# A change to a kernel

A Trainium2 kernel in raw Bass. Each change is traced through the code before it is run; then its result is given, and at the end why.

## The inputs

From the reference program:

~~~python
kernel_name = 'mk_flamingo_gated_d1_seqx_r8_243b42'
~~~

The reference program's inputs, by name, type and shape:

~~~text
x: float32 [8, 128, 512]
ctx_4096: float32 [8, 128, 512]
g_xattn: float32 [1]
g_ffn: float32 [1]
L0_xattn_Wq: float32 [512, 512]
L0_xattn_bq: float32 [512]
L0_xattn_Wk: float32 [512, 128]
L0_xattn_bk: float32 [128]
L0_xattn_Wv: float32 [512, 128]
L0_xattn_bv: float32 [128]
L0_xattn_Wo: float32 [512, 512]
L0_xattn_bo: float32 [512]
L0_ffn_w1: float32 [1792, 512]
L0_ffn_w1_scale: float32 [14, 4]
L0_ffn_w3: float32 [1792, 512]
L0_ffn_w3_scale: float32 [14, 4]
L0_ffn_w2: float32 [512, 1792]
L0_ffn_w2_scale: float32 [4, 14]
~~~

## The kernel

This version passes the check below.

~~~python
from contextlib import ExitStack
import concourse.bass as bass
from concourse import mybir
F32 = mybir.dt.float32
F32R = mybir.dt.float32r
F16 = mybir.dt.float16
BF16 = mybir.dt.bfloat16
ALU = mybir.AluOpType
ACT = mybir.ActivationFunctionType
AX = mybir.AxisListType
P = 128
NBATCH = 8
DM = 512
KB = DM // P
HEADS = 32
KVH = 8
GJ = HEADS // KVH
DH = DM // HEADS
KVD = KVH * DH
PAIRS = KVH // 2
ROWS = 96
VC = 3 * DH + 1
FF = 1792
NCH = FF // P
HALVES = 2
HT = NBATCH // HALVES
TOK = HT * P
W13 = 2 * KB * P
CW = W13 + DM
NSC = CW // P
CHUNKS = HALVES * NCH
NEARLY = 3
NE, NL = 4, 4
EPS = 1e-5
SCALE = DH ** -0.5
KV0, Q0, O0 = 0, KB * 2 * KVD, KB * 2 * KVD + KB * DM
PW = O0 + KB * DM
BQ, BK, BO = 0, DM, DM + 2 * KVD
GATE, SC = BO + DM, BO + DM + 2
SMALL = SC + NCH * NSC
def build(nc, x, ctxt, wproj, small, wff, out):
    with ExitStack() as ctx:
        def sb(name, shape, dt=F32):
            return ctx.enter_context(nc.sbuf_tensor(name, shape, dt))
        def sem(name):
            return ctx.enter_context(nc.semaphore(name))
        def need(eng, s, n):
            if isinstance(n, int) and n <= 0:
                return
            eng.wait_ge(s, n)
        def r32(ap):
            return ap.bitcast(F32)
        X = sb("X", [P, NBATCH, DM])
        x2H = sb("x2H", [P, KB, NBATCH * P], F32R)
        x2L = sb("x2L", [P, KB, NBATCH * P], F32R)
        smallrow = sb("smallrow", [P, SMALL])
        tg = sb("tg", [P, 2])
        w13H = sb("w13H", [P, 2, W13], F32R)
        w13L = sb("w13L", [P, 2, W13], F32R)
        ps = ctx.enter_context(nc.psum_tensor("ps", [P, 8, 512], F32))
        W0, W1, W2, PVB = (ps[:, 4 + i, :] for i in range(4))
        att = ctx.enter_context(ExitStack())
        def sa(name, shape, dt=F32):
            return att.enter_context(nc.sbuf_tensor(name, shape, dt))
        raw = sa("raw", [P, PW])
        WpH = sa("WpH", [P, PW], F32R)
        WpL = sa("WpL", [P, PW], F32R)
        ident = sa("ident", [P, P])
        neghalf = sa("neghalf", [P, 1])
        sel = sa("sel", [P, 2, P])
        one2 = sa("one2", [P, P])
        ones = sa("ones", [P, P], F32R)
        brow = sa("brow", [P, GATE], F32R)
        ct = sa("ct", [P, DM])
        ctH = sa("ctH", [P, DM], F32R)
        ctL = sa("ctL", [P, DM], F32R)
        st1, mv1, ve1, rs1 = sa("st1", [P, 6]), sa("mv1", [P, 2]), sa("ve1", [P, 1]), sa("rs1", [P, 1])
        st2, mv2, ve2, rs2 = sa("st2", [P, 6]), sa("mv2", [P, 2]), sa("ve2", [P, 1]), sa("rs2", [P, 1])
        xn = sa("xn", [P, DM])
        xTH = sa("xTH", [P, DM], F32R)
        xTL = sa("xTL", [P, DM], F32R)
        Qtok = sa("Qtok", [P, PAIRS * GJ, 3, 32], F32R)
        Ktok = sa("Ktok", [P, PAIRS, 2, 3, 2, DH], F32R)
        Qst = sa("Qst", [P, PAIRS, GJ * P], F32R)
        Kst = sa("Kst", [P, PAIRS, 2, P], F32R)
        mx = sa("mx", [P, PAIRS, GJ, 2])
        Mtok = sa("Mtok", [P, PAIRS, GJ, 2, 2])
        vres = sa("vres", [P, KVH, DH])
        Vp = sa("Vp", [P, NBATCH, KVH, VC + 1], BF16)
        E = sa("E", [P, NE, GJ * P])
        PH = sa("PH", [P, KVH, GJ * P], F16)
        PL = sa("PL", [P, NL, GJ * P], F16)
        rden = sa("rden", [P, HEADS])
        on = sa("on", [P, HEADS, DH])
        aTH = sa("aTH", [P, DM], F32R)
        aTL = sa("aTL", [P, DM], F32R)
        x2n = sa("x2n", [P, DM])
        att.close()
        wres = sb("wres", [P, NCH, CW])
        w2H = sb("w2H", [P, 2, DM], F32R)
        w2L = sb("w2L", [P, 2, DM], F32R)
        T = sb("T", [P, 2, TOK])
        A = sb("A", [P, 2, TOK])
        hf = sb("hf", [P, 2, TOK])
        hH = sb("hH", [P, 2, TOK], F32R)
        hL = sb("hL", [P, 2, TOK], F32R)
        small_in, wkv_in, wq_in, wo_in = sem("small_in"), sem("wkv_in"), sem("wq_in"), sem("wo_in")
        x_in, xres_in, ct_in = sem("x_in"), sem("xres_in"), sem("ct_in")
        wff_in = [sem(f"wff_in{c}") for c in range(NCH)]
        consts = sem("consts")
        zeros = sem("zeros")
        selrows = sem("selrows")
        tanhg = sem("tanhg")
        browH_ok, brow_ok = sem("browH_ok"), sem("brow_ok")
        wpH_ok, wpL_ok, woL_ok = sem("wpH_ok"), sem("wpL_ok"), sem("woL_ok")
        stats1, mean1, ve1_ok, rs1_ok, xn_ok = (sem(n) for n in ("stats1", "mean1", "ve1_ok", "rs1_ok", "xn_ok"))
        stats2, mean2, ve2_ok, rs2_ok, x2n_ok = (sem(n) for n in ("stats2", "mean2", "ve2_ok", "rs2_ok", "x2n_ok"))
        ctH_ok, ctL_ok = sem("ctH_ok"), sem("ctL_ok")
        xT_ps, xTH_ok, xTL_ok = sem("xT_ps"), sem("xTH_ok"), sem("xTL_ok")
        kv_ps, q_ps = sem("kv_ps"), sem("q_ps")
        qtokH, qtokL, ktokH, ktokL = sem("qtokH"), sem("qtokL"), sem("ktokH"), sem("ktokL")
        v1_ok, r1_ok, v2_ok, v3_ok = sem("v1_ok"), sem("r1_ok"), sem("v2_ok"), sem("v3_ok")
        kst_ps, kst_ok, qst_ps, qst_ok = sem("kst_ps"), sem("kst_ok"), sem("qst_ps"), sem("qst_ok")
        s_ps, max_ok, mH_ok, mL_ok = sem("s_ps"), sem("max_ok"), sem("mH_ok"), sem("mL_ok")
        mT_ps, mrows = sem("mT_ps"), sem("mrows")
        st_ps, exp_ok, pL_ok = sem("st_ps"), sem("exp_ok"), sem("pL_ok")
        pv_ps, pv_read, on_ok = sem("pv_ps"), sem("pv_read"), sem("on_ok")
        aT_ps, aTH_ok, aTL_ok = sem("aT_ps"), sem("aTH_ok"), sem("aTL_ok")
        o_ps, x2_ok, xcopy_ok = sem("o_ps"), sem("x2_ok"), sem("xcopy_ok")
        x2T_ps, x2H_ok, x2L_ok = sem("x2T_ps"), sem("x2H_ok"), sem("x2L_ok")
        scaled = sem("scaled")
        w13H_ok, w13L_ok, w2H_ok, w2L_ok = sem("w13H_ok"), sem("w13L_ok"), sem("w2H_ok"), sem("w2L_ok")
        g_ps, u_ps, t_ok, a_ok, h_ok, hH_ok, hL_ok = (sem(n) for n in ("g_ps", "u_ps", "t_ok", "a_ok", "h_ok", "hH_ok", "hL_ok"))
        y_used = sem("y_used")
        y_ps, fin_ok, out_done = sem("y_ps"), sem("fin_ok"), sem("out_done")
        block = ctx.enter_context(nc.Block())
        def first(i):
            return isinstance(i, int) and i == -2
        def attention(eng, step):
            for i in (-2, -1, 0):
                step(i, i + 2, i + 1 if i > -2 else None, i if i > -1 else None, None)
            with eng.Fori(1, NBATCH - 2) as i:
                step(i, i + 2, i + 1, i, i - 1)
            for i in (NBATCH - 2, NBATCH - 1, NBATCH):
                step(i, None, i + 1 if i < NBATCH - 1 else None, i if i < NBATCH else None, i - 1)
        def feed_forward(eng, ffn):
            for h in range(HALVES):
                c0 = h * NCH
                ffn(h, c0, 0, 0, 1)
                ffn(h, c0 + 1, 1, 1, 2)
                with eng.Fori(1, NCH // 2 - 1) as p:
                    ffn(h, c0 + 2 * p, 2 * p, 0, 2 * p + 1)
                    ffn(h, c0 + 2 * p + 1, 2 * p + 1, 1, 2 * p + 2)
                ffn(h, c0 + NCH - 2, NCH - 2, 0, NCH - 1)
                ffn(h, c0 + NCH - 1, NCH - 1, 1, 0 if h < HALVES - 1 else None)
        @block.sync
        def _(sp):
            sp.dma_start(xn[:], x[0]).then_inc(x_in, 16)
            sp.dma_start(smallrow[:], small.broadcast_to([P, SMALL])).then_inc(small_in, 16)
            sp.dma_start(raw[:, Q0:O0], wproj[:, Q0:O0]).then_inc(wq_in, 16)
            sp.dma_start(raw[:, O0:PW], wproj[:, O0:PW]).then_inc(wo_in, 16)
            sp.wait_ge(xT_ps, 1)
            sp.dma_start(xn[:], x[1]).then_inc(x_in, 16)
            sp.wait_ge(ctL_ok, 1)
            sp.dma_start(ct[:], ctxt[1]).then_inc(ct_in, 16)
            sp.dma_start(X[:], x.rearrange("b p n -> p b n")).then_inc(xres_in, 16)
            with sp.Fori(2, NBATCH) as b:
                sp.wait_ge(ctL_ok, b)
                sp.dma_start(ct[:], ctxt[b]).then_inc(ct_in, 16)
                sp.wait_ge(xT_ps, b)
                sp.dma_start(xn[:], x[b]).then_inc(x_in, 16)
            sp.wait_ge(wpL_ok, 2)
            sp.wait_ge(woL_ok, 1)
            for c in range(NCH):
                if c == NEARLY:
                    sp.wait_ge(x2L_ok, NBATCH)
                sp.dma_start(wres[:, c, :], wff[c]).then_inc(wff_in[c], 16)
            with sp.Fori(0, NBATCH) as t:
                sp.wait_ge(fin_ok, t + 1)
                sp.dma_start(out[t], X[:, t, :]).then_inc(out_done, 16)
            sp.wait_ge(out_done, 16 * NBATCH)
        @block.gpsimd
        def _(pool):
            pool.memset(neghalf[:], -0.5).then_inc(consts, 1)
            pool.memset(ident[:], 0.0).then_inc(consts, 1)
            pool.memset(one2[:], 0.0).then_inc(consts, 1)
            pool.memset(sel[:], 1.0).then_inc(consts, 1)
            pool.wait_ge(consts, 4)
            pool.affine_select(out=ident[:], in_=ident[:], compare_op=ALU.not_equal, fill=1.0, base=0,
                               pattern=[[-1, P]], channel_multiplier=1).then_inc(consts, 1)
            pool.affine_select(out=one2[:], in_=one2[:], compare_op=ALU.not_equal, fill=1.0, base=0,
                               pattern=[[0, P]], channel_multiplier=1).then_inc(consts, 1)
            pool.affine_select(out=sel[:], in_=sel[:], compare_op=ALU.is_ge, fill=0.0, base=-ROWS,
                               pattern=[[-2, 2], [0, P]], channel_multiplier=1).then_inc(consts, 1)
            pool.wait_ge(consts, 7)
            pool.affine_select(out=one2[:], in_=one2[:], compare_op=ALU.not_equal, fill=1.0, base=-32,
                               pattern=[[0, P]], channel_multiplier=1).then_inc(consts, 1)
            pool.affine_select(out=sel[:], in_=sel[:], compare_op=ALU.is_ge, fill=0.0, base=ROWS + 1,
                               pattern=[[2, 2], [0, P]], channel_multiplier=-1).then_inc(consts, 1)
            def step(i, a, f, b, l):
                def low(g):
                    pool.wait_ge(exp_ok, 2 * (8 * b + g + 1))
                    need(pool, pv_ps, 8 * b + g - NL + 1)
                    pool.tensor_tensor(PL[:, g % NL, :], E[:, g % NE, :], PH[:, g, :], ALU.subtract).then_inc(pL_ok, 1)
                if b is not None:
                    low(0)
                if a is not None:
                    need(pool, xn_ok, a)
                    pool.wait_ge(ve1_ok, a + 1)
                    pool.tensor_tensor(rs1[:], ve1[:], neghalf[:], ALU.pow).then_inc(rs1_ok, 1)
                if b is not None:
                    low(1)
                if a is not None:
                    pool.wait_ge(ctH_ok, a + 1)
                    need(pool, kv_ps, a)
                    pool.tensor_tensor(ctL[:], ct[:], r32(ctH[:]), ALU.subtract).then_inc(ctL_ok, 1)
                if first(i):
                    pool.memset(Vp[:, :, :, 3 * DH:VC], 1.0).then_inc(consts, 1)
                    pool.wait_ge(wpH_ok, 3)
                    pool.tensor_tensor(WpL[:, O0:PW], raw[:, O0:PW], r32(WpH[:, O0:PW]), ALU.subtract).then_inc(woL_ok, 1)
                if b is not None:
                    for g in range(2, 5):
                        low(g)
                if l is not None:
                    need(pool, x2n_ok, l)
                    pool.wait_ge(ve2_ok, l + 1)
                    pool.tensor_tensor(rs2[:], ve2[:], neghalf[:], ALU.pow).then_inc(rs2_ok, 1)
                if b is not None:
                    for g in range(5, KVH):
                        low(g)
            attention(pool, step)
            for c in range(NCH):
                w = wres[:, c, :].rearrange("p (a n) -> p a n", n=P)
                s = smallrow[:, SC + c * NSC:SC + (c + 1) * NSC].unsqueeze(2).broadcast_to([P, NSC, P])
                pool.wait_ge(wff_in[c], 16)
                pool.tensor_tensor(w, w, s, ALU.mult).then_inc(scaled, 1)
        @block.scalar
        def _(act):
            act.dma_start(ct[:], ctxt[0]).then_inc(ct_in, 16)
            act.dma_start(raw[:, KV0:Q0], wproj[:, KV0:Q0]).then_inc(wkv_in, 16)
            def weights_high(s, c0, c1):
                act.wait_ge(s, 16)
                act.activation(WpH[:, c0:c1], raw[:, c0:c1], ACT.Copy).then_inc(wpH_ok, 1)
            def step(i, a, f, b, l):
                def exps(g):
                    act.wait_ge(st_ps, 8 * b + g + 1)
                    need(act, pL_ok, 8 * b + g - NE + 1)
                    act.activation(E[:, g % NE, :], ps[:, g % 2, :], ACT.Exp, scale=SCALE).then_inc(exp_ok, 1)
                    need(act, pv_ps, 8 * b + g - KVH + 1)
                    act.activation(PH[:, g, :], ps[:, g % 2, :], ACT.Exp, scale=SCALE).then_inc(exp_ok, 1)
                def stack(h):
                    act.wait_ge(kst_ps, 4 * f + h + 1)
                    act.activation(Kst[0:ROWS, h, :, :], W0[0:ROWS, 0:2 * P].rearrange("p (g k) -> p g k", g=2),
                                   ACT.Copy).then_inc(kst_ok, 1)
                    act.wait_ge(qst_ps, 4 * f + h + 1)
                    act.activation(Qst[0:ROWS, h, :], W1[0:ROWS, :], ACT.Copy).then_inc(qst_ok, 1)
                def max_rows(n, h):
                    act.wait_ge(mT_ps, 4 * n + h + 1)
                    act.activation(Qst[ROWS:ROWS + 4, h, :], (W1 if h == 1 else W0)[0:4, :], ACT.Copy).then_inc(mrows, 1)
                if b is not None:
                    exps(0)
                if f is not None:
                    stack(0)
                if b is not None:
                    exps(1)
                if a is not None:
                    act.wait_ge(ct_in, 16 * (a + 1))
                    need(act, kv_ps, a)
                    act.activation(ctH[:], ct[:], ACT.Copy).then_inc(ctH_ok, 1)
                if b is not None:
                    max_rows(b, 2)
                if first(i):
                    weights_high(wkv_in, KV0, Q0)
                    act.wait_ge(small_in, 16)
                    act.activation(tg[:], smallrow[:, GATE:GATE + 2], ACT.Tanh).then_inc(tanhg, 1)
                    act.activation(brow[:], smallrow[:, 0:GATE], ACT.Copy).then_inc(browH_ok, 1)
                    weights_high(wq_in, Q0, O0)
                if l is not None:
                    act.wait_ge(aT_ps, l + 1)
                    need(act, o_ps, l)
                    act.activation(aTH[:], W1, ACT.Copy).then_inc(aTH_ok, 1)
                if b is not None:
                    exps(2)
                if f is not None:
                    stack(1)
                if b is not None:
                    exps(3)
                    max_rows(b, 3)
                if a is not None:
                    act.wait_ge(xT_ps, a + 1)
                    need(act, q_ps, a)
                    act.activation(xTH[:], W1, ACT.Copy).then_inc(xTH_ok, 1)
                if b is not None:
                    exps(4)
                if f is not None:
                    stack(2)
                if b is not None:
                    exps(5)
                if f is not None:
                    max_rows(f, 0)
                if b is not None:
                    exps(6)
                if f is not None:
                    stack(3)
                if b is not None:
                    exps(7)
                if l is not None:
                    act.wait_ge(x2T_ps, l + 1)
                    act.activation(x2H[:, :, bass.ds(l * P, P)], W1.rearrange("p (k n) -> p k n", k=KB),
                                   ACT.Copy).then_inc(x2H_ok, 1)
                if a is not None:
                    act.wait_ge(q_ps, a + 1)
                    need(act, qst_ps, 4 * a)
                    need(act, qtokL, a)
                    act.activation(Qtok[:, :, 0:3:2, :], W2.rearrange("p (a d) -> p a d", d=32)
                                   .unsqueeze(2).broadcast_to([P, PAIRS * GJ, 2, 32]), ACT.Copy).then_inc(qtokH, 1)
                    act.wait_ge(kv_ps, a + 1)
                    need(act, ktokL, 2 * a)
                    for gg in range(2):
                        act.activation(Ktok[:, :, gg, 0:2, gg, :],
                                       W0[:, 0:KVD].rearrange("p (a g d) -> p a g d", a=PAIRS, g=2)[:, :, gg, :]
                                       .unsqueeze(2).broadcast_to([P, PAIRS, 2, DH]), ACT.Copy).then_inc(ktokH, 1)
                if f is not None:
                    max_rows(f, 1)
                if first(i):
                    weights_high(wo_in, O0, PW)
            attention(act, step)
            def ffn(h, c, n, s, ahead):
                if ahead is not None:
                    split13(c + 1, ahead, 1 - s)
                act.wait_ge(g_ps, c + 1)
                need(act, a_ok, c - 1)
                act.activation(T[:, s, :], (W0, W2)[s], ACT.Tanh, scale=0.5).then_inc(t_ok, 1)
                need(act, y_used, c - 1 - h)
                act.activation(w2H[:, s, :], wres[:, n, W13:CW], ACT.Copy).then_inc(w2H_ok, 1)
                act.wait_ge(h_ok, c + 1)
                act.activation(hH[:, s, :], hf[:, s, :], ACT.Copy).then_inc(hH_ok, 1)
            def split13(c, n, s):
                act.wait_ge(scaled, n + 1)
                need(act, u_ps, c - 1)
                act.activation(w13H[:, s, :], wres[:, n, 0:W13], ACT.Copy).then_inc(w13H_ok, 1)
            split13(0, 0, 0)
            feed_forward(act, ffn)
        @block.vector
        def _(dve):
            dve.memset(r32(Ktok[:]), 0.0).then_inc(zeros, 1)
            dve.memset(r32(Qst[ROWS:P, :, :]), 0.0).then_inc(zeros, 1)
            def weights_low(n, c0, c1):
                dve.wait_ge(wpH_ok, n)
                dve.tensor_tensor(WpL[:, c0:c1], raw[:, c0:c1], r32(WpH[:, c0:c1]), ALU.subtract).then_inc(wpL_ok, 1)
            def step(i, a, f, b, l):
                def pv_sum(b, q):
                    n = 4 * b + q
                    dve.wait_ge(pv_ps, 8 * b + 2 * q + 2)
                    if q == 0:
                        need(dve, aT_ps, b)
                    v = PVB[:, 0:8 * VC].rearrange("p (h c) -> p h c", c=VC)
                    o = on[:, 8 * q:8 * q + 8, :]
                    r = rden[:, 8 * q:8 * q + 8]
                    dve.tensor_reduce(o, v[:, :, 0:3 * DH].rearrange("p h (t d) -> p h d t", t=3), AX.X, ALU.add).then_inc(pv_read, 1)
                    dve.reciprocal(r, v[:, :, 3 * DH]).then_inc(pv_read, 1)
                    dve.wait_ge(pv_read, 2 * n + 2)
                    dve.tensor_tensor(o, o, r.unsqueeze(2).broadcast_to([P, 8, DH]), ALU.mult).then_inc(on_ok, 1)
                def maxima(f, h):
                    dve.wait_ge(s_ps, 4 * f + h + 1)
                    dve.tensor_reduce(mx[:, h, :, :], ps[:, 2:4, :].rearrange("p b (j g k) -> p (b j) g k", j=2, g=2),
                                      AX.X, ALU.max).then_inc(max_ok, 1)
                    dve.wait_ge(max_ok, 4 * f + h + 1)
                    need(dve, mT_ps, 4 * (f - 1) + h + 1)
                    dve.tensor_scalar(Mtok[:, h, :, :, 0].bitcast(F32R), mx[:, h, :, :], -1.0, None, ALU.mult).then_inc(mH_ok, 1)
                    dve.wait_ge(mH_ok, 4 * f + h + 1)
                    dve.scalar_tensor_tensor(out=Mtok[:, h, :, :, 1], in0=mx[:, h, :, :], scalar=-1.0,
                                             in1=Mtok[:, h, :, :, 0], op0=ALU.mult, op1=ALU.subtract).then_inc(mL_ok, 1)
                if a is not None:
                    dve.wait_ge(x_in, 16 * (a + 1))
                    dve.bn_stats(st1[:], xn[:]).then_inc(stats1, 1)
                    dve.wait_ge(stats1, a + 1)
                if b is not None:
                    maxima(b, 3)
                if a is not None:
                    dve.bn_aggr(mv1[:], st1[:]).then_inc(mean1, 1)
                    dve.wait_ge(mean1, a + 1)
                    dve.tensor_scalar(ve1[:], mv1[:, 1:2], EPS, None, ALU.add).then_inc(ve1_ok, 1)
                if first(i):
                    dve.wait_ge(consts, 9)
                    dve.tensor_copy(ones[:], one2[:]).then_inc(selrows, 1)
                    dve.wait_ge(browH_ok, 1)
                    dve.tensor_tensor(brow[32:64, :], smallrow[32:64, 0:GATE], r32(brow[32:64, :]),
                                      ALU.subtract).then_inc(brow_ok, 1)
                    weights_low(1, KV0, Q0)
                if l is not None:
                    pv_sum(l, 3)
                if a is not None:
                    dve.wait_ge(rs1_ok, a + 1)
                    dve.tensor_scalar(xn[:], xn[:], mv1[:, 0:1], rs1[:, 0:1], ALU.subtract, ALU.mult).then_inc(xn_ok, 1)
                if first(i):
                    dve.tensor_copy(Kst[ROWS:P, :, :, :], sel[ROWS:P, :, :].unsqueeze(1)
                                    .broadcast_to([P - ROWS, PAIRS, 2, P])).then_inc(selrows, 1)
                    weights_low(2, Q0, O0)
                if f is not None:
                    maxima(f, 0)
                if l is not None:
                    dve.wait_ge(aTH_ok, l + 1)
                    dve.tensor_tensor(aTL[:], W1, r32(aTH[:]), ALU.subtract).then_inc(aTL_ok, 1)
                if b is not None:
                    pv_sum(b, 0)
                if a is not None:
                    dve.wait_ge(xTH_ok, a + 1)
                    dve.tensor_tensor(xTL[:], W1, r32(xTH[:]), ALU.subtract).then_inc(xTL_ok, 1)
                if l is not None:
                    dve.wait_ge(o_ps, l + 1)
                    if isinstance(l, int) and l == 0:
                        dve.wait_ge(xres_in, 16)
                    need(dve, x2T_ps, l)
                    dve.scalar_tensor_tensor(out=x2n[:], in0=W2, scalar=tg[:, 0:1], in1=X[:, l, :],
                                             op0=ALU.mult, op1=ALU.add).then_inc(x2_ok, 1)
                    dve.wait_ge(x2_ok, l + 1)
                    dve.bn_stats(st2[:], x2n[:]).then_inc(stats2, 1)
                    dve.tensor_copy(X[:, l, :], x2n[:]).then_inc(xcopy_ok, 1)
                    dve.wait_ge(stats2, l + 1)
                if f is not None:
                    maxima(f, 1)
                if l is not None:
                    dve.bn_aggr(mv2[:], st2[:]).then_inc(mean2, 1)
                    dve.wait_ge(mean2, l + 1)
                    dve.tensor_scalar(ve2[:], mv2[:, 1:2], EPS, None, ALU.add).then_inc(ve2_ok, 1)
                if b is not None:
                    pv_sum(b, 1)
                if l is not None:
                    dve.wait_ge(rs2_ok, l + 1)
                    dve.wait_ge(xcopy_ok, l + 1)
                    dve.tensor_scalar(x2n[:], x2n[:], mv2[:, 0:1], rs2[:, 0:1], ALU.subtract, ALU.mult).then_inc(x2n_ok, 1)
                if f is not None:
                    maxima(f, 2)
                if b is not None:
                    pv_sum(b, 2)
                if l is not None:
                    dve.wait_ge(x2H_ok, l + 1)
                    dve.tensor_tensor(x2L[:, :, bass.ds(l * P, P)], W1.rearrange("p (k n) -> p k n", k=KB),
                                      r32(x2H[:, :, bass.ds(l * P, P)]), ALU.subtract).then_inc(x2L_ok, 1)
                if a is not None:
                    dve.wait_ge(qtokH, a + 1)
                    dve.tensor_tensor(Qtok[:, :, 1, :], W2.rearrange("p (a d) -> p a d", d=32),
                                      r32(Qtok[:, :, 0, :]), ALU.subtract).then_inc(qtokL, 1)
                    dve.wait_ge(ktokH, 2 * a + 2)
                    for gg in range(2):
                        dve.tensor_tensor(Ktok[:, :, gg, 2, gg, :],
                                          W0[:, 0:KVD].rearrange("p (a g d) -> p a g d", a=PAIRS, g=2)[:, :, gg, :],
                                          r32(Ktok[:, :, gg, 0, gg, :]), ALU.subtract).then_inc(ktokL, 1)
                    v = W0[:, KVD:2 * KVD].rearrange("p (g d) -> p g d", g=KVH)
                    vp = Vp[:, a, :, :]
                    dve.tensor_copy(vp[:, :, 0:DH], v).then_inc(v1_ok, 1)
                    dve.wait_ge(v1_ok, a + 1)
                    dve.tensor_tensor(vres[:], v, vp[:, :, 0:DH], ALU.subtract).then_inc(r1_ok, 1)
                    dve.wait_ge(r1_ok, a + 1)
                    dve.tensor_copy(vp[:, :, DH:2 * DH], vres[:]).then_inc(v2_ok, 1)
                    dve.wait_ge(v2_ok, a + 1)
                    dve.tensor_tensor(vp[:, :, 2 * DH:3 * DH], vres[:], vp[:, :, DH:2 * DH], ALU.subtract).then_inc(v3_ok, 1)
            attention(dve, step)
            def split13(c, n, s):
                dve.wait_ge(w13H_ok, c + 1)
                dve.tensor_tensor(w13L[:, s, :], wres[:, n, 0:W13], r32(w13H[:, s, :]), ALU.subtract).then_inc(w13L_ok, 1)
            def final(h):
                for t in range(HT):
                    n = h * HT + t
                    dve.wait_ge(y_ps, n + 1)
                    dve.scalar_tensor_tensor(out=X[:, n, :], in0=ps[:, t, :], scalar=tg[:, 1:2], in1=X[:, n, :],
                                             op0=ALU.mult, op1=ALU.add).then_inc(fin_ok, 1)
            def ffn(h, c, n, s, ahead):
                if ahead is not None:
                    split13(c + 1, ahead, 1 - s)
                if isinstance(c, int) and c == NCH:
                    final(0)
                dve.wait_ge(t_ok, c + 1)
                need(dve, h_ok, c - 1)
                dve.scalar_tensor_tensor(out=A[:, s, :], in0=T[:, s, :], scalar=1.0, in1=(W0, W2)[s],
                                         op0=ALU.add, op1=ALU.mult).then_inc(a_ok, 1)
                dve.wait_ge(u_ps, c + 1)
                dve.wait_ge(a_ok, c + 1)
                need(dve, hL_ok, c - 1)
                dve.scalar_tensor_tensor(out=hf[:, s, :], in0=A[:, s, :], scalar=0.5, in1=(W1, PVB)[s],
                                         op0=ALU.mult, op1=ALU.mult).then_inc(h_ok, 1)
                dve.wait_ge(w2H_ok, c + 1)
                dve.tensor_tensor(w2L[:, s, :], wres[:, n, W13:CW], r32(w2H[:, s, :]), ALU.subtract).then_inc(w2L_ok, 1)
                dve.wait_ge(hH_ok, c + 1)
                dve.tensor_tensor(hL[:, s, :], hf[:, s, :], r32(hH[:, s, :]), ALU.subtract).then_inc(hL_ok, 1)
            split13(0, 0, 0)
            feed_forward(dve, ffn)
            final(1)
        @block.tensor
        def _(pe):
            def three(out_ap, aH, aL, bH, bL, start, stop):
                pe.matmul(out_ap, aH, bH, start=start, stop=False)
                pe.matmul(out_ap, aH, bL, start=False, stop=False)
                return pe.matmul(out_ap, aL, bH, start=False, stop=stop)
            def turn(out_ap, in_ap):
                return pe.matmul(out_ap, in_ap, ident[:], start=True, stop=True, is_transpose=True)
            def project(bank, width, H, L, w0, bias):
                pe.matmul(bank[:, 0:width], ones[:], brow[:, bias:bias + width], start=True, stop=False)
                for k in range(KB):
                    c = slice(w0 + k * width, w0 + (k + 1) * width)
                    m = three(bank[:, 0:width], H[:, k * P:(k + 1) * P], L[:, k * P:(k + 1) * P],
                              WpH[:, c], WpL[:, c], False, k == KB - 1)
                return m
            def step(i, a, f, b, l):
                def scores_t(g):
                    pe.wait_ge(mrows, 4 * b + g // 2 + 1)
                    need(pe, exp_ok, 2 * (8 * b + g - 1))
                    pe.matmul(ps[:, g % 2, :], Kst[:, g // 2, g % 2, :], Qst[:, g // 2, :],
                              start=True, stop=True).then_inc(st_ps, 1)
                def values(b, g):
                    pe.wait_ge(pL_ok, 8 * b + g + 1)
                    if g % 2 == 0:
                        need(pe, pv_read, 2 * (4 * b + g // 2))
                    for j in range(GJ):
                        h = (g % 2) * GJ + j
                        o = PVB[:, h * VC:(h + 1) * VC]
                        v = Vp[:, b, g, 0:VC]
                        pe.matmul(o, PH[:, g, j * P:(j + 1) * P], v, start=True, stop=False)
                        m = pe.matmul(o, PL[:, g % NL, j * P:(j + 1) * P], v, start=False, stop=True)
                    m.then_inc(pv_ps, 1)
                def stack_k(h):
                    for gg in range(2):
                        m = turn(W0[0:ROWS, gg * P:(gg + 1) * P],
                                 r32(Ktok[:, h, gg, :, :, :].rearrange("p t g d -> p (t g d)")))
                    m.then_inc(kst_ps, 1)
                def stack_q(h):
                    for j in range(GJ):
                        m = turn(W1[0:ROWS, j * P:(j + 1) * P],
                                 r32(Qtok[:, h * GJ + j, :, :].rearrange("p t d -> p (t d)")))
                    m.then_inc(qst_ps, 1)
                def scores(f, h):
                    pe.wait_ge(kst_ok, 4 * f + h + 1)
                    pe.wait_ge(qst_ok, 4 * f + h + 1)
                    need(pe, max_ok, 4 * f + h)
                    for j in range(GJ):
                        m = pe.matmul(ps[:, 2 + j // 2, (j % 2) * 2 * P:(j % 2 + 1) * 2 * P],
                                      Qst[0:ROWS, h, j * P:(j + 1) * P], Kst[0:ROWS, h, :, :], start=True, stop=True)
                    m.then_inc(s_ps, 1)
                def rows_max(n, h, bank):
                    pe.wait_ge(mL_ok, 4 * n + h + 1)
                    for j in range(GJ):
                        m = turn(bank[0:4, j * P:(j + 1) * P], Mtok[:, h, j, :, :].rearrange("p g t -> p (g t)"))
                    m.then_inc(mT_ps, 1)
                if b is not None:
                    scores_t(0)
                    scores(b, 3)
                    scores_t(1)
                if f is not None:
                    pe.wait_ge(ktokL, 2 * f + 2)
                    pe.wait_ge(r1_ok, f + 1)
                    stack_k(0)
                    pe.wait_ge(qtokL, f + 1)
                    if b is not None:
                        pe.wait_ge(mrows, 4 * b + 2)
                    else:
                        pe.wait_ge(xTL_ok, 1)
                    stack_q(0)
                if l is not None:
                    values(l, 6)
                    values(l, 7)
                if b is not None:
                    if f is not None:
                        pe.wait_ge(kst_ok, 4 * f + 1)
                    rows_max(b, 2, W0)
                if b is not None:
                    scores_t(2)
                    scores_t(3)
                if f is not None:
                    scores(f, 0)
                if l is not None:
                    pe.wait_ge(on_ok, 4 * l + 4)
                    if f is not None:
                        pe.wait_ge(qst_ok, 4 * f + 1)
                    elif b is not None:
                        pe.wait_ge(mrows, 4 * b + 2)
                    else:
                        pe.wait_ge(x2L_ok, l)
                    for k in range(KB):
                        m = turn(W1[:, k * P:(k + 1) * P], on[:, k * 8:(k + 1) * 8, :].rearrange("p h d -> p (h d)"))
                    m.then_inc(aT_ps, 1)
                if b is not None:
                    pe.wait_ge(v3_ok, b + 1)
                    values(b, 0)
                    values(b, 1)
                if f is not None:
                    if b is not None:
                        pe.wait_ge(mrows, 4 * b + 3)
                    else:
                        pe.wait_ge(kst_ok, 4 * f + 1)
                    stack_k(1)
                    if l is not None:
                        pe.wait_ge(aTL_ok, l + 1)
                    else:
                        pe.wait_ge(qst_ok, 4 * f + 1)
                    stack_q(1)
                if l is not None:
                    pe.wait_ge(aTL_ok, l + 1)
                    pe.wait_ge(woL_ok, 1)
                    project(W2, DM, aTH, aTL, O0, BO).then_inc(o_ps, 1)
                if b is not None:
                    if f is not None:
                        pe.wait_ge(kst_ok, 4 * f + 2)
                    else:
                        pe.wait_ge(mrows, 4 * b + 3)
                    rows_max(b, 3, W0)
                if a is not None:
                    pe.wait_ge(xn_ok, a + 1)
                    if f is not None:
                        pe.wait_ge(qst_ok, 4 * f + 2)
                    for k in range(KB):
                        m = turn(W1[:, k * P:(k + 1) * P], xn[:, k * P:(k + 1) * P])
                    m.then_inc(xT_ps, 1)
                if b is not None:
                    scores_t(4)
                    scores_t(5)
                if f is not None:
                    scores(f, 1)
                if b is not None:
                    values(b, 2)
                    values(b, 3)
                if f is not None:
                    if b is not None:
                        pe.wait_ge(mrows, 4 * b + 4)
                    else:
                        pe.wait_ge(kst_ok, 4 * f + 2)
                    stack_k(2)
                    if a is not None:
                        pe.wait_ge(xTL_ok, a + 1)
                    else:
                        pe.wait_ge(qst_ok, 4 * f + 2)
                    stack_q(2)
                if a is not None:
                    pe.wait_ge(xTL_ok, a + 1)
                    if first(i):
                        pe.wait_ge(selrows, 1)
                        pe.wait_ge(brow_ok, 1)
                        pe.wait_ge(wpL_ok, 2)
                    if l is not None:
                        pe.wait_ge(x2_ok, l + 1)
                    project(W2, DM, xTH, xTL, Q0, BQ).then_inc(q_ps, 1)
                if f is not None:
                    pe.wait_ge(kst_ok, 4 * f + 3)
                    rows_max(f, 0, W0)
                if b is not None:
                    scores_t(6)
                    scores_t(7)
                if f is not None:
                    scores(f, 2)
                if b is not None:
                    values(b, 4)
                    values(b, 5)
                if f is not None:
                    pe.wait_ge(mrows, 4 * f + 1)
                    stack_k(3)
                    pe.wait_ge(qst_ok, 4 * f + 3)
                    stack_q(3)
                if a is not None:
                    pe.wait_ge(ctL_ok, a + 1)
                    if f is not None:
                        pe.wait_ge(kst_ok, 4 * f + 4)
                    project(W0, 2 * KVD, ctH, ctL, KV0, BK).then_inc(kv_ps, 1)
                if l is not None:
                    pe.wait_ge(x2n_ok, l + 1)
                    if f is not None:
                        pe.wait_ge(qst_ok, 4 * f + 4)
                    for k in range(KB):
                        m = turn(W1[:, k * P:(k + 1) * P], x2n[:, k * P:(k + 1) * P])
                    m.then_inc(x2T_ps, 1)
                if f is not None:
                    if l is not None:
                        pe.wait_ge(x2L_ok, l + 1)
                    else:
                        pe.wait_ge(qst_ok, 4 * f + 4)
                    rows_max(f, 1, W1)
            pe.wait_ge(consts, 9)
            pe.wait_ge(zeros, 2)
            attention(pe, step)
            def gu(c, s, h):
                pe.wait_ge(w13L_ok, c + 1)
                need(pe, h_ok, c - 1)
                for m0, bank, done in ((0, (W0, W2)[s], g_ps), (KB, (W1, PVB)[s], u_ps)):
                    for k in range(KB):
                        w = slice((m0 + k) * P, (m0 + k + 1) * P)
                        t = slice(h * TOK, (h + 1) * TOK)
                        m = three(bank, w13H[:, s, w], w13L[:, s, w], x2H[:, k, t], x2L[:, k, t], k == 0, k == KB - 1)
                    m.then_inc(done, 1)
            def y(c, s, start, stop):
                pe.wait_ge(hL_ok, c + 1)
                pe.wait_ge(w2L_ok, c + 1)
                for t in range(HT):
                    w = slice(t * P, (t + 1) * P)
                    m = three(ps[:, t, :], hH[:, s, w], hL[:, s, w], w2H[:, s, :], w2L[:, s, :], start, stop)
                    if stop:
                        m.then_inc(y_ps, 1)
                if not stop:
                    m.then_inc(y_used, 1)
            pe.wait_ge(x2L_ok, NBATCH)
            for h in range(HALVES):
                c = h * NCH
                gu(c, 0, h)
                if h:
                    y(c - 1, 1, False, True)
                gu(c + 1, 1, h)
                if h:
                    pe.wait_ge(fin_ok, h * HT)
                y(c, 0, True, False)
                with pe.Fori(1, NCH // 2) as p:
                    gu(c + 2 * p, 0, h)
                    y(c + 2 * p - 1, 1, False, False)
                    gu(c + 2 * p + 1, 1, h)
                    y(c + 2 * p, 0, False, False)
            y(CHUNKS - 1, 1, False, True)
def kernel(**inputs):
    import numpy as np
    import concourse.bacc as bacc
    from concourse.bass_utils import run_bass_kernel_spmd
    f = {k: np.asarray(v) for k, v in inputs.items()}
    ctxt = f["ctx_4096"].reshape(NBATCH, P, KB, P).transpose(0, 3, 2, 1).reshape(NBATCH, P, DM)
    def rows(w):
        return w.reshape(KB, P, w.shape[1]).transpose(1, 0, 2).reshape(P, -1)
    def pairs(w):
        return w.reshape(-1, PAIRS, 2, GJ, DH).transpose(0, 1, 3, 2, 4).reshape(-1, DM)
    wkv = np.concatenate([f["L0_xattn_Wk"], f["L0_xattn_Wv"]], axis=1)
    wproj = np.concatenate([rows(wkv), rows(pairs(f["L0_xattn_Wq"])), rows(f["L0_xattn_Wo"])], axis=1)
    w1, w3 = (f[n].reshape(NCH, P, KB, P).transpose(0, 3, 2, 1).reshape(NCH, P, DM) for n in ("L0_ffn_w1", "L0_ffn_w3"))
    w2 = f["L0_ffn_w2"].reshape(DM, NCH, P).transpose(1, 2, 0)
    wff = np.concatenate([w1, w3, w2], axis=2)
    scales = np.concatenate([f["L0_ffn_w1_scale"], f["L0_ffn_w3_scale"], f["L0_ffn_w2_scale"].T], axis=1)
    small = np.concatenate([pairs(f["L0_xattn_bq"][None])[0], f["L0_xattn_bk"], f["L0_xattn_bv"], f["L0_xattn_bo"],
                            f["g_xattn"], f["g_ffn"], scales.reshape(-1)])[None]
    nc = bacc.Bacc("TRN2", target_bir_lowering=False, num_devices=1)
    arrays = {"x": f["x"], "ctxt": ctxt, "wproj": wproj, "small": small, "wff": wff}
    arrays = {k: np.ascontiguousarray(v) for k, v in arrays.items()}
    args = [nc.dram_tensor("in_" + k, v.shape, F32, kind="ExternalInput").ap() for k, v in arrays.items()]
    out = nc.dram_tensor("out", arrays["x"].shape, F32, kind="ExternalOutput").ap()
    build(nc, *args, out)
    r = run_bass_kernel_spmd(nc, [{"in_" + k: v for k, v in arrays.items()}], core_ids=[0])
    return r.results[0]["out"]
~~~

## The check

Each version is built for the chip and then run in the instruction-level simulator with its race detector on. The run must end, and the outputs must be finite and agree with the reference within bounds. A version can fail by a data race, a semaphore race, a deadlock, NaN or inf, wrong values, a read of memory that it has not written, or a refusal by the build. The simulator fills memory that was never written with NaN and refuses most reads of bytes that still belong to an earlier tile.

## Change 1, to the kernel above

~~~diff
--- before.py
+++ after.py
@@ -248,10 +248,11 @@
                     act.activation(E[:, g % NE, :], ps[:, g % 2, :], ACT.Exp, scale=SCALE).then_inc(exp_ok, 1)
                     need(act, pv_ps, 8 * b + g - KVH + 1)
                     act.activation(PH[:, g, :], ps[:, g % 2, :], ACT.Exp, scale=SCALE).then_inc(exp_ok, 1)
-                def stack(h):
+                def stack_k(h):
                     act.wait_ge(kst_ps, 4 * f + h + 1)
                     act.activation(Kst[0:ROWS, h, :, :], W0[0:ROWS, 0:2 * P].rearrange("p (g k) -> p g k", g=2),
                                    ACT.Copy).then_inc(kst_ok, 1)
+                def stack_q(h):
                     act.wait_ge(qst_ps, 4 * f + h + 1)
                     act.activation(Qst[0:ROWS, h, :], W1[0:ROWS, :], ACT.Copy).then_inc(qst_ok, 1)
                 def max_rows(n, h):
@@ -259,10 +260,13 @@
                     act.activation(Qst[ROWS:ROWS + 4, h, :], (W1 if h == 1 else W0)[0:4, :], ACT.Copy).then_inc(mrows, 1)
                 if b is not None:
                     exps(0)
-                if f is not None:
-                    stack(0)
+                    max_rows(b, 1)
+                if f is not None:
+                    stack_k(0)
                 if b is not None:
                     exps(1)
+                if f is not None:
+                    stack_q(0)
                 if a is not None:
                     act.wait_ge(ct_in, 16 * (a + 1))
                     need(act, kv_ps, a)
@@ -282,9 +286,12 @@
                 if b is not None:
                     exps(2)
                 if f is not None:
-                    stack(1)
+                    stack_k(1)
                 if b is not None:
                     exps(3)
+                if f is not None:
+                    stack_q(1)
+                if b is not None:
                     max_rows(b, 3)
                 if a is not None:
                     act.wait_ge(xT_ps, a + 1)
@@ -293,27 +300,23 @@
                 if b is not None:
                     exps(4)
                 if f is not None:
-                    stack(2)
+                    stack_k(2)
                 if b is not None:
                     exps(5)
                 if f is not None:
+                    stack_q(2)
                     max_rows(f, 0)
                 if b is not None:
                     exps(6)
-                if f is not None:
-                    stack(3)
-                if b is not None:
-                    exps(7)
                 if l is not None:
                     act.wait_ge(x2T_ps, l + 1)
                     act.activation(x2H[:, :, bass.ds(l * P, P)], W1.rearrange("p (k n) -> p k n", k=KB),
                                    ACT.Copy).then_inc(x2H_ok, 1)
-                if a is not None:
-                    act.wait_ge(q_ps, a + 1)
-                    need(act, qst_ps, 4 * a)
-                    need(act, qtokL, a)
-                    act.activation(Qtok[:, :, 0:3:2, :], W2.rearrange("p (a d) -> p a d", d=32)
-                                   .unsqueeze(2).broadcast_to([P, PAIRS * GJ, 2, 32]), ACT.Copy).then_inc(qtokH, 1)
+                if f is not None:
+                    stack_k(3)
+                if b is not None:
+                    exps(7)
+                if a is not None:
                     act.wait_ge(kv_ps, a + 1)
                     need(act, ktokL, 2 * a)
                     for gg in range(2):
@@ -321,7 +324,13 @@
                                        W0[:, 0:KVD].rearrange("p (a g d) -> p a g d", a=PAIRS, g=2)[:, :, gg, :]
                                        .unsqueeze(2).broadcast_to([P, PAIRS, 2, DH]), ACT.Copy).then_inc(ktokH, 1)
                 if f is not None:
-                    max_rows(f, 1)
+                    stack_q(3)
+                if a is not None:
+                    act.wait_ge(q_ps, a + 1)
+                    need(act, qst_ps, 4 * a)
+                    need(act, qtokL, a)
+                    act.activation(Qtok[:, :, 0:3:2, :], W2.rearrange("p (a d) -> p a d", d=32)
+                                   .unsqueeze(2).broadcast_to([P, PAIRS * GJ, 2, 32]), ACT.Copy).then_inc(qtokH, 1)
                 if first(i):
                     weights_high(wo_in, O0, PW)
             attention(act, step)
@@ -371,6 +380,8 @@
                     dve.wait_ge(mH_ok, 4 * f + h + 1)
                     dve.scalar_tensor_tensor(out=Mtok[:, h, :, :, 1], in0=mx[:, h, :, :], scalar=-1.0,
                                              in1=Mtok[:, h, :, :, 0], op0=ALU.mult, op1=ALU.subtract).then_inc(mL_ok, 1)
+                if l is not None:
+                    pv_sum(l, 3)
                 if a is not None:
                     dve.wait_ge(x_in, 16 * (a + 1))
                     dve.bn_stats(st1[:], xn[:]).then_inc(stats1, 1)
@@ -388,8 +399,9 @@
                     dve.tensor_tensor(brow[32:64, :], smallrow[32:64, 0:GATE], r32(brow[32:64, :]),
                                       ALU.subtract).then_inc(brow_ok, 1)
                     weights_low(1, KV0, Q0)
-                if l is not None:
-                    pv_sum(l, 3)
+                if f is not None:
+                    dve.wait_ge(r1_ok, f + 1)
+                    dve.tensor_copy(Vp[:, f, :, DH:2 * DH], vres[:]).then_inc(v2_ok, 1)
                 if a is not None:
                     dve.wait_ge(rs1_ok, a + 1)
                     dve.tensor_scalar(xn[:], xn[:], mv1[:, 0:1], rs1[:, 0:1], ALU.subtract, ALU.mult).then_inc(xn_ok, 1)
@@ -397,6 +409,9 @@
                     dve.tensor_copy(Kst[ROWS:P, :, :, :], sel[ROWS:P, :, :].unsqueeze(1)
                                     .broadcast_to([P - ROWS, PAIRS, 2, P])).then_inc(selrows, 1)
                     weights_low(2, Q0, O0)
+                if f is not None:
+                    dve.wait_ge(v2_ok, f + 1)
+                    dve.tensor_tensor(Vp[:, f, :, 2 * DH:3 * DH], vres[:], Vp[:, f, :, DH:2 * DH], ALU.subtract).then_inc(v3_ok, 1)
                 if f is not None:
                     maxima(f, 0)
                 if l is not None:
@@ -432,16 +447,13 @@
                     dve.tensor_scalar(x2n[:], x2n[:], mv2[:, 0:1], rs2[:, 0:1], ALU.subtract, ALU.mult).then_inc(x2n_ok, 1)
                 if f is not None:
                     maxima(f, 2)
-                if b is not None:
-                    pv_sum(b, 2)
                 if l is not None:
                     dve.wait_ge(x2H_ok, l + 1)
                     dve.tensor_tensor(x2L[:, :, bass.ds(l * P, P)], W1.rearrange("p (k n) -> p k n", k=KB),
                                       r32(x2H[:, :, bass.ds(l * P, P)]), ALU.subtract).then_inc(x2L_ok, 1)
-                if a is not None:
-                    dve.wait_ge(qtokH, a + 1)
-                    dve.tensor_tensor(Qtok[:, :, 1, :], W2.rearrange("p (a d) -> p a d", d=32),
-                                      r32(Qtok[:, :, 0, :]), ALU.subtract).then_inc(qtokL, 1)
+                if b is not None:
+                    pv_sum(b, 2)
+                if a is not None:
                     dve.wait_ge(ktokH, 2 * a + 2)
                     for gg in range(2):
                         dve.tensor_tensor(Ktok[:, :, gg, 2, gg, :],
@@ -452,10 +464,9 @@
                     dve.tensor_copy(vp[:, :, 0:DH], v).then_inc(v1_ok, 1)
                     dve.wait_ge(v1_ok, a + 1)
                     dve.tensor_tensor(vres[:], v, vp[:, :, 0:DH], ALU.subtract).then_inc(r1_ok, 1)
-                    dve.wait_ge(r1_ok, a + 1)
-                    dve.tensor_copy(vp[:, :, DH:2 * DH], vres[:]).then_inc(v2_ok, 1)
-                    dve.wait_ge(v2_ok, a + 1)
-                    dve.tensor_tensor(vp[:, :, 2 * DH:3 * DH], vres[:], vp[:, :, DH:2 * DH], ALU.subtract).then_inc(v3_ok, 1)
+                    dve.wait_ge(qtokH, a + 1)
+                    dve.tensor_tensor(Qtok[:, :, 1, :], W2.rearrange("p (a d) -> p a d", d=32),
+                                      r32(Qtok[:, :, 0, :]), ALU.subtract).then_inc(qtokL, 1)
             attention(dve, step)
             def split13(c, n, s):
                 dve.wait_ge(w13H_ok, c + 1)
@@ -544,30 +555,29 @@
                     m.then_inc(mT_ps, 1)
                 if b is not None:
                     scores_t(0)
-                    scores(b, 3)
-                    scores_t(1)
+                    pe.wait_ge(qst_ok, 4 * b + 4)
+                    rows_max(b, 1, W1)
                 if f is not None:
                     pe.wait_ge(ktokL, 2 * f + 2)
                     pe.wait_ge(r1_ok, f + 1)
                     stack_k(0)
+                if l is not None:
+                    values(l, 6)
+                    values(l, 7)
+                if b is not None:
+                    scores_t(1)
+                    scores(b, 3)
+                if f is not None:
                     pe.wait_ge(qtokL, f + 1)
                     if b is not None:
                         pe.wait_ge(mrows, 4 * b + 2)
                     else:
                         pe.wait_ge(xTL_ok, 1)
                     stack_q(0)
-                if l is not None:
-                    values(l, 6)
-                    values(l, 7)
                 if b is not None:
                     if f is not None:
                         pe.wait_ge(kst_ok, 4 * f + 1)
                     rows_max(b, 2, W0)
-                if b is not None:
-                    scores_t(2)
-                    scores_t(3)
-                if f is not None:
-                    scores(f, 0)
                 if l is not None:
                     pe.wait_ge(on_ok, 4 * l + 4)
                     if f is not None:
@@ -580,6 +590,11 @@
                         m = turn(W1[:, k * P:(k + 1) * P], on[:, k * 8:(k + 1) * 8, :].rearrange("p h d -> p (h d)"))
                     m.then_inc(aT_ps, 1)
                 if b is not None:
+                    scores_t(2)
+                    scores_t(3)
+                if f is not None:
+                    scores(f, 0)
+                if b is not None:
                     pe.wait_ge(v3_ok, b + 1)
                     values(b, 0)
                     values(b, 1)
@@ -645,6 +660,13 @@
                 if b is not None:
                     scores_t(6)
                     scores_t(7)
+                if l is not None:
+                    pe.wait_ge(x2n_ok, l + 1)
+                    if f is not None:
+                        pe.wait_ge(qst_ok, 4 * f + 3)
+                    for k in range(KB):
+                        m = turn(W1[:, k * P:(k + 1) * P], x2n[:, k * P:(k + 1) * P])
+                    m.then_inc(x2T_ps, 1)
                 if f is not None:
                     scores(f, 2)
                 if b is not None:
@@ -653,26 +675,17 @@
                 if f is not None:
                     pe.wait_ge(mrows, 4 * f + 1)
                     stack_k(3)
-                    pe.wait_ge(qst_ok, 4 * f + 3)
-                    stack_q(3)
                 if a is not None:
                     pe.wait_ge(ctL_ok, a + 1)
                     if f is not None:
                         pe.wait_ge(kst_ok, 4 * f + 4)
                     project(W0, 2 * KVD, ctH, ctL, KV0, BK).then_inc(kv_ps, 1)
-                if l is not None:
-                    pe.wait_ge(x2n_ok, l + 1)
-                    if f is not None:
-                        pe.wait_ge(qst_ok, 4 * f + 4)
-                    for k in range(KB):
-                        m = turn(W1[:, k * P:(k + 1) * P], x2n[:, k * P:(k + 1) * P])
-                    m.then_inc(x2T_ps, 1)
                 if f is not None:
                     if l is not None:
                         pe.wait_ge(x2L_ok, l + 1)
                     else:
-                        pe.wait_ge(qst_ok, 4 * f + 4)
-                    rows_max(f, 1, W1)
+                        pe.wait_ge(qst_ok, 4 * f + 3)
+                    stack_q(3)
             pe.wait_ge(consts, 9)
             pe.wait_ge(zeros, 2)
             attention(pe, step)
~~~

### Trace

1. Hunks in order.
- ACT `stack` is split into `stack_k` (W0 to Kst, kst_ok) and `stack_q` (W1 to Qst, qst_ok).
- ACT `max_rows(b, 1)` now follows `exps(0)` in the next step. `stack_k(0)` comes before `exps(1)` and `stack_q(0)` after it.
- ACT pairs 1 and 2 are split around `exps(3)` and `exps(5)`.
- ACT x2H moves ahead of `stack_k(3)`. The Ktok copy precedes `stack_q(3)`, and the Qtok copy comes last.
- DVE `pv_sum(l, 3)` goes first. The v2 and v3 pieces of Vp move to the next step, indexed by f. `pv_sum(b, 2)` follows x2L, and the Qtok low part comes after the K and V parts.
- PE moves `rows_max(b, 1, W1)` into the next step. `stack_k(0)` and `values(l, 6/7)` now precede `scores_t(1)` and `scores(b, 3)`.
- PE puts aT before `scores_t(2/3)`, x2T before `scores(f, 2)`, and `stack_q(3)` at the end.

2. Trips: i=-2 has a=0. i=-1 has a=1, f=0. i=0 has a=2, f=1, b=0. i=1..5 have all four. i=6 has f=7, b=6, l=5. i=7 has b=7, l=6. i=8 has l=7.

3. Does i=-2 run? PE does xT, then q_ps=1, then kv_ps=1. ACT takes xTH, then `wait_ge(kv_ps, 1)`, then `wait_ge(q_ps, 1)`. DVE takes ktokH=2, gives ktokL=2, v1_ok=1 and r1_ok=1, then waits qtokH=1. ACT gives that after kv, so there is no cycle.

4. i=-1: PE `stack_k(0)` waits ktokL 2 and r1_ok 1, so W0 is free of its K and V readers. `stack_q(0)` waits qtokL 1 and xTL_ok 1. DVE writes v2 after r1_ok 1 and v3 after v2_ok 1. The next write of vres comes later on DVE, after the `v2_ok` wait; the v3 read of vres is older on that queue, with many DVE instructions and waits between. PE `stack_k(3)` waits mrows 1, which ACT supplies with `max_rows(0, 0)` before its own `stack_k(3)`. kv waits kst_ok 4. `stack_q(3)` waits qst_ok 3. The Qtok copy on ACT waits qst_ps 4, issued by `stack_q(3)`, whose ACT half is earlier. This trip ends.

5. i=0, bank W1: `rows_max(0, 1, W1)` waits qst_ok 4, so `stack_q(3)` has been read out. mT_ps goes 1 to 2, and ACT `max_rows(0, 1)` waits mT_ps 2 and makes mrows 2. `stack_q(0)` waits mrows 2. The counts keep their order: h=0 in one step, then h=1, 2, 3 in the next. W1 is ordered here.

6. i=0, the stacked operands. Which instructions of batch b still read pair 0 when batch f's pair 0 is written? The readers are `scores_t(0)` and `scores_t(1)`, through `Kst[:, g // 2, g % 2, :]` and `Qst[:, g // 2, :]`. For g=1 that is `Kst[:, 0, 1, :]`, all 128 partitions. The writer is ACT `Kst[0:ROWS, h, :, :]` with h=0, both g halves, partitions 0 to 95. The bytes overlap.

7. What orders the reader before the writer? ACT's `stack_k(0)` waits only `kst_ps, 4 * f + h + 1` = 5. PE raises kst_ps to 5 at the last transpose of `stack_k(0)`. The old PE order was `scores_t(0)`, `scores(b, 3)`, `scores_t(1)`, `stack_k(0)`. The Trainium skill's TensorE page says matmuls complete in program order, so kst_ps 5 implied that `scores_t(1)` was finished. The new PE order is `scores_t(0)`, `rows_max(b, 1, W1)`, `stack_k(0)`, [values], `scores_t(1)`. Now kst_ps 5 says nothing about `scores_t(1)`.

8. Could another wait on ACT cover it? The ACT queue runs `exps(0)` (st_ps 1), `max_rows(0, 1)` (mT_ps 2), `stack_k(0)` (kst_ps 5), and then `exps(1)`, whose `st_ps` 2 is the signal of `scores_t(1)`. That wait sits after the write. On the PE side, `scores_t(1)` waits `mrows, 4 * b + g // 2 + 1` = 1 and `exp_ok` 0, which is dropped by `need`. Neither depends on kst_ok 5, so the reverse order is not enforced either. The pair is unordered both ways.

9. A middle trip, i=2 (b=2, f=3, l=1): PE issues `stack_k(0)` giving kst_ps 13, then `values(1, 6)` and `values(1, 7)`, which are sixteen matmuls with waits on pL_ok 15 and 16. Only then does `scores_t(1)` come. ACT needs kst_ps 13 alone to overwrite Kst pair 0 with batch 3's keys. In that window the write is likely to land first, and batch 2's heads of g=1 would be scored against batch 3's keys. The conflict recurs up to i=6.

10. Does the same happen for Qst pair 0? PE `stack_q(0)` is still after `scores_t(1)`, and ACT `stack_q(0)` waits its qst_ps and follows `exps(1)`. That one is closed. Pair 1: `scores_t(2)` and `scores_t(3)` precede PE `stack_k(1)`. Pair 2: `scores_t(4/5)` precede `stack_k(2)`. Pair 3: `scores_t(6/7)` precede `stack_k(3)`, and `scores(b, 3)` is far earlier. Only Kst pair 0 is exposed.

11. Remaining places.
- aT in W1 waits qst_ok 4f+1; at i=7 it waits mrows 30, and at i=8 x2L_ok 7.
- x2T waits qst_ok 4f+3, which covers `stack_q(2)`. At i=7 and i=8 the last W1 user is aT, covered by the aTL_ok wait before `project`.
- `stack_q(3)` waits x2L_ok l+1, and x2H precedes ACT `stack_k(3)`, so no cycle forms.
- `values(b, 0)` waits v3_ok b+1; v3 for batch b is written in the step before.
- DVE `pv_sum(l, 3)` waits pv_ps 8l+8. PE reaches `values(l, 7)` after `stack_k(0)`, which needs only the previous step's ktokL and r1_ok. Pool's `low(7)` was in the previous step too. No deadlock is seen.

12. Weighing: no hang or build refusal precedes i=0. At i=0 the ACT write to `Kst[0:ROWS, 0, :, :]` and the PE read in `scores_t(1)` have no semaphore path between them on any schedule. The race detector should report this first; wrong scores would be its later consequence. The forecast is a data race.

Verdict before the run: it fails with a data race (chance of passing: 3 in 100).

### Result

The version failed with a data race.

~~~text
RaceCondition: Single-core race (core 0)
WRITE(Kst) without proper synchronization with prior op READ(Kst) which is PE instruction #108, but this WRITE is only synchronized with PE instructions through #107.
Prior Instruction I-1832 :  PE Matmult wait:S[mrows]>=1 out=[dt.float32@ps_set+512:[[4096, 128], [1, 512]]] in=[dt.float32r@Qst_set:[[2048, 128], [1, 512]], dt.float32r@Kst_set+128:[[1024, 128], [1, 128]]] start_tensor_calc=True stop_tensor_calc=True tile_size=(128, 128) tile_position=(0, 0)  update:S[st_ps]++1
Current Instruction I-404 : ACT Activation wait:S[kst_ps]>=5 out=[dt.float32r@Kst_set:[[1024, 96], [1, 256]]] in=[dt.float32@ps_set+2048:[[4096, 96], [1, 256]], 0, 1, 0] func=ActivationFunctionType.Copy  update:S[kst_ok]++1
~~~

## Trying a fix

Step 7 found this: PE #108 is `scores_t(1)` at b=0, and `S[kst_ps]>=5` covers only through #107. ACT's `stack_k(0)` needs a wait on `st_ps` at 8b+2 before it. Placing that on ACT keeps the new PE order. Pairs 1 to 3 are ordered.

~~~diff
--- before.py
+++ after.py
@@ -262,4 +262,5 @@
                     exps(0)
                     max_rows(b, 1)
+                    act.wait_ge(st_ps, 8 * b + 2)
                 if f is not None:
                     stack_k(0)
~~~

At b=0 the wait is for 2, the increment of `scores_t(1)`, so Kst pair 0 is read before ACT writes it; other trips add 8 per batch. The risk is a cycle, but before `scores_t(1)` PE needs `qst_ok`, `ktokL`, `r1_ok`, `pL_ok`, `pv_read`, `exp_ok` and old `mrows` counts, all supplied by earlier work. The rotated W0, W1 and Vp uses look ordered too, though a second hidden race remains possible. Chance of passing: 90 in 100.

The patched version passed the check.

The pass confirms that ACT's added wait orders `stack_k(0)` after `scores_t(1)` and forms no cycle in the simulator; the patched version was not run on a chip. It cures the fault. The try's list of what PE needs before `scores_t(1)` lacks `mL_ok` at 4·b + 2, which DVE's `maxima` supplies in the step before. The patch gives up the overlap of ACT's Kst copy with `values(l, 6)`, `values(l, 7)` and `scores_t(1)`. Issuing PE's `scores_t(1)` ahead of `stack_k(0)` is another place to mend, at the cost of part of the new PE order.

## Why change 1 failed

The deciding rule is from the Trainium skill's TensorE page: matmuls start and complete in program order, so a semaphore vouches only for matmuls issued up to the one that raises it. Before change 1, `scores_t(1)` stood ahead of PE's `stack_k(0)`; after it, `scores_t(1)` stands behind, and `kst_ps` no longer vouches for its read of `Kst`.

On a chip. The failing version would be exposed too: nothing holds the ACT write until the read, so batch b's scores for g=1 could use batch f's keys. The effect on a chip is not run.

The trace in hindsight. The forecast of a data race was right. Steps 6 to 8 decided it, and they hold. Recounted: i=2 gives kst_ps 13 and pL_ok 15 and 16, with 2·8 = 16 matmuls in between; i=7 gives mrows 30. The pass of the patched version supports steps 4, 5, 10 and 11 in the simulator: the W1 order, the delayed v2 and v3 pieces, and the absence of a deadlock are kept there unchanged. The key mix-up in step 9 is not run.

To carry over. When an instruction that raises a semaphore is moved earlier on its queue, list every instruction that it now overtakes. Check whether whoever waits on that semaphore overwrites what one of them still reads, or touches what one of them writes, with no other wait that orders the two.
